# A change to a kernel

A Trainium2 kernel in raw Bass for eight cores. Each change is traced through the code before it is run; then its result is given, and at the end why.

## The inputs

From the reference program:

~~~python
kernel_name = 'mk_conv_preact_d4_conv_nhwc256_r4_4f69e1'
~~~

The reference program's inputs, by name, type and shape, before any split over the cores:

~~~text
x: float32 [2, 64, 64, 64]
L0_conv_kernel: float32 [3, 3, 2, 32, 64]
L0_conv_bias: float32 [64]
L1_conv_W: float32 [64, 64]
L2_conv_W: float32 [64, 64]
L3_conv_W_in: float32 [256, 64]
L3_conv_conv_w: float32 [128, 1, 4]
L3_conv_conv_b: float32 [128]
L3_conv_W_out: float32 [64, 128]
~~~

## The kernel

This version passes the check below. Parts that the changes do not touch are left out, as marked.

~~~python
from contextlib import ExitStack
import concourse.bass as bass
from concourse import mybir
F32 = mybir.dt.float32
F16 = mybir.dt.float16
U32 = mybir.dt.uint32
ALU = mybir.AluOpType
ACT = mybir.ActivationFunctionType
CORES = 8
B, IMG, C = 2, 64, 64
SHARES = CORES // B
T = IMG * IMG
HALVES = 2
HC = HALVES * C
HT = T // HALVES
HROWS = IMG // HALVES
QT = T // SHARES
SEAMS = SHARES
CTX = C // 2
LAYERS = 2
BANK = 512
CHUNKS = HT // BANK
TILES = T // 128
HTILES = HT // 128
DI = 128
TAPS = 4
GN_EPS = 1e-5
SIM_EPS = 1e-12
XN_SCALE = 256.0
P_SCALE = 2.0 ** 14
RELU_SCALE = P_SCALE ** 0.5 / XN_SCALE ** 2
T_SCALE = 16.0
EXPONENT = 0x7F800000
STEP_TILES = 4
GROUPS = T // BANK
PCOLS = STEP_TILES * BANK
COLUMNS = 2
QUAD = 32
QUADS = 128 // QUAD
def blocks_in_order():
    order = []
    for g in range(0, GROUPS, COLUMNS):
        own = range(g, g + COLUMNS)
        inner = [(a, q) for a in own for q in own if q <= a]
        if g:
            inner.sort(key=lambda block: block[0] == block[1])
            order += inner + [(a, q) for a in range(g + COLUMNS, GROUPS) for q in own]
        else:
            order += [(a, q) for q in own for a in range(q, CHUNKS)]
            order += [(a, q) for a in range(CHUNKS, GROUPS) for q in own]
    return order
BLOCKS = blocks_in_order()
STEPS = len(BLOCKS)
QUARTERED = [step for step, (a, g) in enumerate(BLOCKS) if a == g and COLUMNS <= g < GROUPS - COLUMNS]
TURNED = [step for step, (a, g) in enumerate(BLOCKS) if a != g or step in QUARTERED]
HALF_BANK = BANK // 2
HALF_TILES = STEP_TILES // 2
QUARTER = HALF_TILES * HALF_BANK
QUARTERED_COLS = PCOLS - QUARTER
AHEAD, MORE_AHEAD = 2, 3
TURN_LAG = 2
R_SLOTS, P_SLOTS, Q_SLOTS, TURN_SLOTS = 3, 4, 3, 4
PAIRS = (0, 2)
Y_BANKS, Z_BANKS = (4, 5), (6, 7)
PARTIALS = [(g, a) for g in range(0, GROUPS, COLUMNS) for a in range(g + COLUMNS, GROUPS)]
def is_turned(step):
    return step in TURNED
def columns_of(step, tile):
    return HALF_BANK if step in QUARTERED and tile < HALF_TILES else BANK
def tiles_of(weights, step, e):
    if step not in QUARTERED:
        return weights[:, e * 2 * BANK:(e + 1) * 2 * BANK].rearrange("p (z c n) -> p z c n", z=HALF_TILES, c=2)
    if e == 0:
        return weights[:, 0:QUARTER].rearrange("p (z c n) -> p z c n", z=HALF_TILES, c=1)
    return weights[:, QUARTER:QUARTERED_COLS].rearrange("p (c z n) -> p z c n", z=HALF_TILES, c=2)
def made_cols(step):
    return slice(0, QUARTERED_COLS if step in QUARTERED else PCOLS)
def turned_before(step):
    return sum(k < step for k in TURNED)
def similar_until(step):
    return min(step + AHEAD + (step >= MORE_AHEAD), STEPS - 1) + 1
def squared_by_dve(step):
    return step == 0
def steps_done(kind, layer, step, others=False):
    return sum((kind(i) != others) * (layer + (i <= step)) for i in range(STEPS))
def partial_of(step):
    a, g = BLOCKS[step]
    first = g - g % COLUMNS
    return PARTIALS.index((first, a)) if a >= first + COLUMNS else None
def sum_order():
    order = []
    for step in range(STEPS + TURN_LAG):
        if is_turned(step - TURN_LAG):
            a, g = BLOCKS[step - TURN_LAG]
            n = partial_of(step - TURN_LAG)
            order.append(("turned", step - TURN_LAG, ("y", a) if n is None else ("z", n)))
        if step < STEPS:
            order.append(("direct", step, ("y", BLOCKS[step][1])))
    return order
SUMS = sum_order()
FIRST_SUM = {to: (kind, step) for kind, step, to in reversed(SUMS)}
LAST_SUM = {to: (kind, step) for kind, step, to in SUMS}
EMPTIED = [[] for _ in range(STEPS)]
for kind, step, to in SUMS:
    if LAST_SUM[to] == (kind, step):
        EMPTIED[min(step + (TURN_LAG if kind == "turned" else 0) + 1, STEPS - 1)].append(to)
def group_of(to):
    return PARTIALS[to[1]][1] if to[0] == "z" else to[1]
LAST_TO = ("y", GROUPS - 1)
LAST_BANKS = (Y_BANKS[(GROUPS - 1) % len(Y_BANKS)], PAIRS[0])
LAST_ADDED = {group_of(to): to for added in EMPTIED for to in added}
FIRST_KEYS = {a: step for step, (a, g) in reversed(list(enumerate(BLOCKS)))}
FIRST_QUERIES = {g: step for step, (a, g) in reversed(list(enumerate(BLOCKS)))}
NORMED = (3, 2, 0, 1)
VALUES_ORDER = (3, 2, 0, 1)
SQUARED_BY_ACT = (slice(0, BANK), slice(BANK, 2 * BANK), slice(2 * BANK, 2 * BANK + BANK // 2))
SQUARED_BY_DVE = (slice(3 * BANK, HT), slice(2 * BANK + BANK // 2, 3 * BANK))
LOW_AHEAD_OF_POOL = 2
SPREAD_BANKS = (4, 5)
VBATCH = 4
VALUE_BATCHES = HTILES // VBATCH
ROWS = BANK // IMG
LEAD = TAPS
STRIP_ROWS = HROWS + 2
TAP_ROWS = {0: 0, 2: CTX, 1: 2 * CTX}
CENTRE_ROW = 3 * CTX
NORM_PACK = 4
LAST_ROW = (HTILES // NORM_PACK - 1) * HALVES
CONST_WIDTHS = (128, HC, 128, LAST_ROW + 32, SEAMS)
START_WARM = 13
STRIPS_SHARED = 2
PLACED_WIDTHS = (3 * C, LAYERS * HC, 1)
WARM_PRODUCTS = ((0, 8), (10, 3), (6, 8), (10, 12))
OWN = 4
PIECE = QT // OWN
def half_of(h):
    return slice(h * C, (h + 1) * C)
def chunk(n):
    return slice(n * BANK, (n + 1) * BANK)
SHARED_COLS = [chunk(n) for n in range(CHUNKS - 1)] + [
    slice(HT - BANK, HT - BANK // 2), slice(HT - BANK // 2, HT)]
WITHIN_HALVES = (slice(0, BANK // 2), slice(BANK // 2, BANK))
SPARE_BANK = 5
def conv_bank(n, within):
    return SPARE_BANK if n == CHUNKS - 1 and within.start >= BANK // 2 else n
def own_piece(n):
    return slice(n * PIECE, (n + 1) * PIECE)
def strip_part(n):
    return 0 if n == 0 else n * ROWS + 2, (n + 1) * ROWS + 2
STRIP_INNER = slice(1, IMG - 1)
STRIP_EDGES = (
# ... lines 152 to 156 left out
    def __init__(self, eng, sem):
        self.eng, self.sem, self.n = eng, sem, 0
    def link(self, ins):
        self.n += 1
        ins.then_inc(self.sem, 1)
        self.eng.wait_ge(self.sem, self.n)
def build(nc, x, x_strips, constants, placed_weights, w_in, dw_w, dw_b, w_out, out):
    with ExitStack() as ctx:
        def sb(name, shape, dt=F32):
            return ctx.enter_context(nc.sbuf_tensor(name, shape, dt))
        def sem(name):
            return ctx.enter_context(nc.semaphore(name))
        X = sb("X", [HC, HT])
        Xn = sb("Xn", [HC, HT])
        Hn, Hsq = sb("Hn", [HC, HT]), sb("Hsq", [HC, HT])
        XS = sb("XS", [128, T], F16)
        XR = sb("XR", [128, T], F16)
        consts = sb("consts", [128, sum(CONST_WIDTHS)])
        starts = [sum(CONST_WIDTHS[:i]) for i in range(len(CONST_WIDTHS))]
        ident, quad_mean, strip_mean, tile_rows, mask = (
            consts[:, a:a + n] for a, n in zip(starts, CONST_WIDTHS))
# ... lines 178 to 202 left out
        w_outT = sb("w_outT", [DI, C])
        bn = sb("bn", [HC, len(SHARED_COLS), 6])
        mv = sb("mv", [HC, 2])
        gmean = sb("gmean", [HC, 1])
# ... lines 207 to 218 left out
        TW = sb("TW", [128, HALVES, HTILES, C])
# ... lines 220 to 228 left out
        before = sb("before", [HC, TAPS - 1])
# ... lines 230 to 233 left out
        PS = ctx.enter_context(nc.psum_tensor("PS", [128, 8, BANK], F32))
        def value_sums(v):
            return PS[:, v, :].rearrange("p (k h d) -> p h k d", h=HALVES, d=C)
# ... lines 237 to 257 left out
        keys_moved = [sem(f"keys{i}_moved") for i in range(CHUNKS)]
        queries_moved = [None] + [sem(f"queries{i}_moved") for i in range(1, GROUPS)]
        t_ready, tw_ready = sem("t_ready"), sem("tw_ready")
        s_ready, relu_done, sq_done, whole_ready, quads_turned, pv_done, turned_used, x_added, y_used, z_used = (
            sem(n) for n in ("s_ready", "relu_done", "sq_done", "whole_ready", "quads_turned", "pv_done", "turned_used",
                             "x_added", "y_used", "z_used"))
        last_half_summed = sem("last_half_summed")
        turned = [sem(f"turned{i}") for i in range(TURN_SLOTS)]
        def wait_squared(eng, layer, step):
            if squared_by_dve(step):
                eng.wait_ge(whole_ready, steps_done(squared_by_dve, layer, step))
            else:
                eng.wait_ge(sq_done, steps_done(squared_by_dve, layer, step, others=True))
        def nth_turned(layer, step):
            return layer * len(TURNED) + turned_before(step)
        def wait_turned(eng, n):
            eng.wait_ge(turned[n % TURN_SLOTS], 16 * QUADS * (n // TURN_SLOTS + 1))
        def wait_weights_used(eng, layer, step):
            if is_turned(step):
                eng.wait_ge(quads_turned, nth_turned(layer, step) + 1)
            eng.wait_ge(pv_done, layer * STEPS + step + 1)
        def wait_summed(eng, layer, to):
            kind, step = LAST_SUM[to]
            if kind == "turned":
                eng.wait_ge(turned_used, nth_turned(layer, step) + 1)
            else:
                eng.wait_ge(pv_done, layer * STEPS + step + 1)
# ... lines 285 to 291 left out
        def _(sp):
# ... lines 293 to 295 left out
            for n in range(CHUNKS):
                first, end = strip_part(n)
                sp.dma_start(strips[:, :, first:end, :], x_strips[:, :, first:end, :]).then_inc(strip_loaded[n], 16)
                if n == 0:
                    sp.dma_start(placed[:], placed_weights).then_inc(placed_loaded, 16)
# ... lines 301 to 304 left out
            for layer in range(LAYERS):
                for i in range(1, CHUNKS):
                    own = chunk(i)
                    sp.wait_ge(lo_ready[0], layer * CHUNKS + i + 1)
                    sp.dma_start(XR[C:HC, own], XS[0:C, own]).then_inc(queries_moved[i], 16)
                    sp.dma_start(XR[0:C, own], XS[C:HC, own]).then_inc(queries_moved[i], 16)
                for i in range(CHUNKS):
                    cols = chunk(CHUNKS + i)
# ... lines 313 to 332 left out
        def _(pool):
# ... lines 334 to 347 left out
            nc.gpsimd.tensor_tensor(w_sq[:], w_diag, w_diag, ALU.mult).then_inc(wsq_ready, 1)
            rows = half_of(1)
            for layer in range(LAYERS):
                pool.wait_ge(lo_ready[0], layer * CHUNKS + LOW_AHEAD_OF_POOL)
                for i in range(CHUNKS):
# ... lines 353 to 357 left out
                    nc.gpsimd.tensor_tensor(XS[rows, at], Xn[rows, cols], XR[rows, at], ALU.subtract).then_inc(
                        lo_ready[1], 1)
            other = half_of(1)
            pool.wait_ge(norm_ready, LAYERS + 2)
            nc.gpsimd.tensor_scalar(before[other, :], X[other, HT - (TAPS - 1):HT], gmean[other, 0:1], rstd[other, 0:1],
                                    ALU.subtract, ALU.mult).then_inc(before_normed, 1)
            pool.wait_ge(before_normed, 1)
            nc.gpsimd.tensor_scalar(seq[0:C, 1:LEAD - 1], before[other, 1:TAPS - 1], mask[other, 0:1], None,
                                    ALU.mult).then_inc(before_ready, 1)
            nc.gpsimd.tensor_scalar(seq[C:2 * C, 1:LEAD], before[other, :], mask[other, 0:1], None,
                                    ALU.mult).then_inc(before_ready, 1)
        @block.scalar
        def _(act):
            def group_std(done):
                act.wait_ge(gmean_ready, done)
                nc.scalar.activation(dev2[:], PS[:, 6, 0:1], ACT.Square, bias=mv[:, 0:1], scale=-1.0).then_inc(dev2_ready, 1)
                act.wait_ge(gvar_ready, done)
                nc.scalar.activation(gstd[:], PS[:, 4, 0:1], ACT.Sqrt, bias=eps[:]).then_inc(std_ready, 1)
# ... lines 376 to 379 left out
            for n in range(CHUNKS):
                act.wait_ge(strip_loaded[n], 16)
                first, end = strip_part(n)
                for h in range(1 if n < STRIPS_SHARED else 0, HALVES):
                    part = strip[h][:, first:end, STRIP_INNER]
                    ins = nc.scalar.activation(part, part, ACT.Identity, bias=nshift[:], scale=rstd[:])
                ins.then_inc(strip_act_ready, 1)
            act.wait_ge(wstd_in, 1)
            nc.scalar.activation(w_pow[:], w_pow[:], ACT.Sqrt).then_inc(wstd_ready, 1)
            for layer in range(LAYERS):
                if layer == 1:
                    act.wait_ge(wtapsT_ready, 1)
                    nc.scalar.activation(w_taps[:].rearrange("p s d -> p (s d)"), PS[:, 3, 0:2 * DI], ACT.Copy)
                    nc.scalar.activation(gate_t[:], PS[0:C, 3, 2 * DI:3 * DI], ACT.Copy)
                    for half in (half_of(0), half_of(1)):
                        nc.scalar.activation(gate_hi[half, :], PS[0:C, 3, 2 * DI:3 * DI], ACT.Copy)
                    nc.scalar.activation(w_outT[:], PS[:, 3, 3 * DI:3 * DI + C], ACT.Copy).then_inc(w_last_ready, 1)
# ... lines 397 to 408 left out
                def high_part(i):
                    act.wait_ge(xn_ready, layer * CHUNKS + i + 1)
                    cols = chunk(i)
                    nc.scalar.activation(XS[0:C, cols], Xn[0:C, cols], ACT.Copy).then_inc(hi_ready[0], 1)
                    if i == 0:
                        nc.scalar.activation(XR[C:HC, cols], Xn[0:C, cols], ACT.Copy).then_inc(first_hi_crossed, 1)
                def relu(step, parts=range(2)):
                    at = layer * STEPS + step
                    if at >= R_SLOTS:
                        wait_squared(act, *divmod(at - R_SLOTS, STEPS))
                    for e in parts:
                        bank = PAIRS[(at * 2 + e) % len(PAIRS)]
                        act.wait_ge(s_ready, at * 2 + e + 1)
                        cols = columns_of(step, e * HALF_TILES)
                        nc.scalar.activation(tiles_of(Rr[at % R_SLOTS], step, e),
                                             PS[:, bank:bank + 2, 0:cols].rearrange("p z (c n) -> p z c n", n=HALF_BANK),
                                             ACT.Relu, scale=RELU_SCALE).then_inc(relu_done, 1)
                def square(step):
                    at = layer * STEPS + step
                    act.wait_ge(relu_done, at * 2 + 2)
                    if at >= P_SLOTS:
                        wait_weights_used(act, *divmod(at - P_SLOTS, STEPS))
                    cols = made_cols(step)
                    nc.scalar.activation(Pp[at % P_SLOTS][:, cols], Rr[at % R_SLOTS][:, cols], ACT.Square).then_inc(sq_done, 1)
# ... lines 433 to 437 left out
                for step in range(STEPS):
                    if step + 1 < STEPS:
                        relu(step + 1)
                    if not squared_by_dve(step):
                        square(step)
            group_std(LAYERS + 2)
            nc.scalar.activation(unread[:], eps[:], ACT.Silu)
            act.wait_ge(norm_ready, LAYERS + 2)
            own = half_of(0)
            for n in range(OWN):
                nc.scalar.activation(seq[C:2 * C, LEAD + n * PIECE:LEAD + (n + 1) * PIECE], X[own, own_piece(n)],
                                     ACT.Identity, bias=nshift[own, :], scale=rstd[own, :]).then_inc(seq_second_ready, 1)
            for n in range(OWN):
                act.wait_ge(uz_ready, n + 1)
# ... lines 452 to 455 left out
        def _(dve):
# ... lines 457 to 461 left out
            link(ins)
            def group_norm(done, mean_column=0, entries=len(SHARED_COLS)):
                nc.vector.bn_aggr(mv[:], bn[:, 0:entries, :].rearrange("p n s -> p (n s)")).then_inc(stats_ready, 1)
                dve.wait_ge(dev2_ready, done)
                nc.vector.tensor_copy(gmean[:], PS[:, 6, mean_column:mean_column + 1])
                dve.wait_ge(std_ready, done)
                nc.vector.reciprocal(rstd0[:], gstd[:])
                link(nc.vector.tensor_scalar(gvar[:], PS[:, 4, 0:1], GN_EPS, None, ALU.add))
                nc.vector.scalar_tensor_tensor(out=newton[:], in0=rstd0[:], scalar=rstd0[:, 0:1], in1=gvar[:],
                                               op0=ALU.mult, op1=ALU.mult)
                nc.vector.tensor_scalar(rhalf[:], rstd0[:], -0.5, None, ALU.mult)
                link(nc.vector.scalar_tensor_tensor(out=mhalf[:], in0=gmean[:], scalar=0.5, in1=rstd0[:],
                                                    op0=ALU.mult, op1=ALU.mult))
# ... lines 475 to 478 left out
            def normalised(out_, in_, rows):
                return nc.vector.tensor_scalar(out_, in_, gmean[rows, 0:1], rstd[rows, 0:1], ALU.subtract, ALU.mult)
            def normalise_strips(n):
                dve.wait_ge(strip_loaded[n], 16)
                first, end = strip_part(n)
                if n < STRIPS_SHARED:
                    part = strip[0][:, first:end, STRIP_INNER]
                    normalised(part, part, slice(0, HC))
                for rows, edge in STRIP_EDGES:
                    part = strips[rows, :, first:end, edge]
                    ins = normalised(part, part, rows)
                ins.then_inc(strip_dve_ready, 1)
            def add_conv(n, cols):
                within = slice(cols.start - n * BANK, cols.stop - n * BANK)
                nc.vector.scalar_tensor_tensor(out=X[:, cols], in0=PS[:, conv_bank(n, within), within],
                                               scalar=conv_bias, in1=X[:, cols], op0=ALU.add,
                                               op1=ALU.add).then_inc(x_updated, 1)
            def scale_value_weights():
                flat = "p l n -> p (l n)"
                dve.wait_ge(wnorm_ready, 1)
                nc.vector.tensor_scalar(w_pow[:].rearrange(flat), PS[:, 4, 0:LAYERS * HC], 1e-30, None,
                                        ALU.max).then_inc(wstd_in, 1)
                dve.wait_ge(wstd_ready, 1)
                bits = w_pow[:].rearrange(flat).bitcast(U32)
                link(nc.vector.tensor_scalar(bits, bits, EXPONENT, None, ALU.bitwise_and))
                mirrored = w_sq[:].rearrange(flat).bitcast(U32)
                link(nc.vector.tensor_scalar(mirrored, bits, EXPONENT, None, ALU.bitwise_xor))
                nc.vector.scalar_tensor_tensor(out=w_scaled[:], in0=w_diag, scalar=T_SCALE / 2, in1=w_sq[:],
                                               op0=ALU.mult, op1=ALU.mult).then_inc(wscaled_ready, 1)
            def output_scales():
                dve.wait_ge(wscaled_ready, 1)
                for l in range(LAYERS):
                    ins = nc.vector.scalar_tensor_tensor(out=w_sq[:, l, :], in0=w_pow[:, l, :],
                                                         scalar=1.0 / (T_SCALE * P_SCALE), in1=ident,
                                                         op0=ALU.mult, op1=ALU.mult)
                link(ins)
                link(nc.vector.tensor_reduce(out=y_unscale[:], in_=w_sq[:], axis=mybir.AxisListType.X, op=ALU.add))
            def last_weights():
                dve.wait_ge(ssm_w_loaded, 16 * 4)
                for i in range(TAPS):
                    ins = nc.vector.tensor_scalar(w_taps_nat[:, i, :], w_in_nat[:, 0, :], dw[:, TAPS - 1 - i:TAPS - i], None,
                                                  ALU.mult)
                ins.then_inc(wtaps_ready, 1)
                gate = w_in_nat[:, 1, :]
                link(nc.vector.scalar_tensor_tensor(out=gate_abs[:], in0=gate, scalar=-1.0, in1=gate, op0=ALU.mult,
                                                    op1=ALU.max))
                link(nc.vector.tensor_reduce(out=gate_max[:], in_=gate_abs[:], axis=mybir.AxisListType.X, op=ALU.max))
                link(nc.vector.tensor_scalar(gate_pow[:], gate_max[:], 1e-30, None, ALU.max))
                bits = gate_pow[:].bitcast(U32)
                link(nc.vector.tensor_scalar(bits, bits, EXPONENT, None, ALU.bitwise_and))
                link(nc.vector.reciprocal(gate_inv[:], gate_pow[:]))
                nc.vector.tensor_scalar(gate_unscale[:], gate_pow[:], 1.0 / (T_SCALE * XN_SCALE), None, ALU.mult)
                nc.vector.tensor_scalar(gate_nat[:], gate, gate_inv[:, 0:1], T_SCALE, ALU.mult, ALU.mult).then_inc(
                    wgate_ready, 1)
            def split_gate():
                dve.wait_ge(w_last_ready, 1)
                for half in (half_of(0), half_of(1)):
                    nc.vector.tensor_tensor(gate_lo[half, :], gate_t[:], gate_hi[0:C, :], ALU.subtract).then_inc(
                        gate_lo_ready, 1)
# ... lines 538 to 551 left out
            for layer in range(LAYERS):
                group_norm(layer + 2)
                dve.wait_ge(norm_ready, layer + 2)
                for n, i in enumerate(NORMED):
                    if n == CHUNKS - 1:
                        dve.wait_ge(n2_ready, layer + 1)
                        nc.vector.tensor_scalar(n2[:], PS[:, 7, 0:128], SIM_EPS, None, ALU.max).then_inc(n2max_ready, 1)
                    normalised(Hn[:, chunk(i)], X[:, chunk(i)], slice(0, HC)).then_inc(h_ready, 1)
                    if n < len(SQUARED_BY_DVE):
                        cols = SQUARED_BY_DVE[n]
                        dve.wait_ge(h_ready, layer * len(NORMED) + n + 1)
                        nc.vector.tensor_tensor(Hsq[:, cols], Hn[:, cols], Hn[:, cols], ALU.mult).then_inc(hsq_dve_ready, 1)
                dve.wait_ge(nrm_ready, layer + 1)
# ... lines 565 to 570 left out
                def unit_vectors(i):
                    dve.wait_ge(bc_ready, layer * CHUNKS + i + 1)
                    cols = chunk(i)
                    nc.vector.tensor_tensor(Xn[:, cols], PS[:, SPREAD_BANKS[i % 2], :], Hn[:, cols], ALU.mult).then_inc(
                        xn_ready, 1)
                def low_part(i):
                    rows, cols = half_of(0), chunk(i)
                    dve.wait_ge(hi_ready[0], layer * CHUNKS + i + 1)
                    nc.vector.tensor_tensor(XS[C:HC, cols], Xn[rows, cols], XS[rows, cols], ALU.subtract).then_inc(
                        lo_ready[0], 1)
                    if i == 0:
                        dve.wait_ge(lo_ready[0], layer * CHUNKS + 1)
                        nc.vector.tensor_copy(XR[rows, cols], XS[C:HC, cols]).then_inc(first_lo_crossed, 1)
# ... lines 584 to 589 left out
                def turn_quads(step):
                    at, n = layer * STEPS + step, nth_turned(layer, step)
                    wait_squared(dve, layer, step)
                    if n >= Q_SLOTS:
                        wait_turned(dve, n - Q_SLOTS)
                    tiles, first = (HALF_TILES, QUARTER) if step in QUARTERED else (STEP_TILES, 0)
                    squares = tiles * tiles * 128
                    nc.vector.transpose(
                        Pq[n % Q_SLOTS][:, 0:squares].rearrange("p (b j k r) -> p k j b r", b=QUADS, j=tiles, k=tiles),
                        Pp[at % P_SLOTS][:, first:first + squares].rearrange("p (k j r b) -> p k j b r", k=tiles, j=tiles,
                                                                             b=QUADS)
                    ).then_inc(quads_turned, 1)
                def whole_square(step):
                    at = layer * STEPS + step
                    dve.wait_ge(relu_done, at * 2 + 2)
                    if at >= P_SLOTS:
                        wait_weights_used(dve, *divmod(at - P_SLOTS, STEPS))
                    cols = made_cols(step)
                    relu = Rr[at % R_SLOTS][:, cols]
                    nc.vector.tensor_tensor(Pp[at % P_SLOTS][:, cols], relu, relu, ALU.mult).then_inc(whole_ready, 1)
                def add_to_image(group, bank, freed, part, within=slice(0, BANK)):
                    nonlocal added
                    first = group % CHUNKS * BANK
                    rows, cols = half_of(group // CHUNKS), slice(first + within.start, first + within.stop)
                    dve.wait_ge(x_added, added)
                    ins = nc.vector.scalar_tensor_tensor(
                        out=X[rows, cols], in0=PS[part * C:(part + 1) * C, bank, within],
                        scalar=y_unscale[rows, layer:layer + 1], in1=X[rows, cols], op0=ALU.mult, op1=ALU.add)
                    ins.then_inc(x_added, 1)
                    added += 1
                    if part and freed is not None:
                        dve.wait_ge(x_added, added)
                        dve.sem_inc(freed, 1)
                def add_sums(group):
                    wait_summed(dve, layer, ("y", group))
                    for part in range(2):
                        add_to_image(group, Y_BANKS[group % len(Y_BANKS)], y_used, part)
                def add_partial(n):
                    wait_summed(dve, layer, ("z", n))
                    for part in range(2):
                        add_to_image(PARTIALS[n][1], Z_BANKS[n % len(Z_BANKS)], z_used, part)
                def statistics(n):
                    return nc.vector.bn_stats(bn[:, n, :], X[:, SHARED_COLS[n]])
                def add_last_halves():
                    for n, within in enumerate(WITHIN_HALVES):
                        if n == 0:
                            dve.wait_ge(last_half_summed, layer + 1)
                        else:
                            dve.wait_ge(turned_used, (layer + 1) * len(TURNED))
                        for part in range(2):
                            add_to_image(GROUPS - 1, LAST_BANKS[n], y_used if n else None, part, within)
                        dve.wait_ge(x_added, added)
                        ins = statistics(CHUNKS - 1 + n)
                    return ins
                for step in range(STEPS):
                    if squared_by_dve(step):
                        whole_square(step)
                    if is_turned(step):
                        turn_quads(step)
                    if (layer, step) == (0, 1):
                        output_scales()
                    if (layer, step) == (0, 16):
                        last_weights()
                    if (layer, step) == (1, 6):
                        split_gate()
                    for to in EMPTIED[step]:
                        group = group_of(to)
                        if to == LAST_TO:
                            link(add_last_halves())
                            continue
                        if to[0] == "z":
                            add_partial(to[1])
                        else:
                            add_sums(group)
                        if group >= CHUNKS and LAST_ADDED[group] == to:
                            dve.wait_ge(x_added, added)
                            statistics(group - CHUNKS)
            group_norm(LAYERS + 2)
            dve.wait_ge(norm_ready, LAYERS + 2)
            own = half_of(0)
            for n in range(OWN):
                at = LEAD - 1 + n * PIECE
                normalised(seq[0:C, at:at + PIECE], X[own, own_piece(n)], own).then_inc(seq_first_ready, 1)
            for n in range(OWN):
                tokens = seq[0:C, LEAD - 1 + n * PIECE:LEAD - 1 + (n + 1) * PIECE]
                dve.wait_ge(seq_first_ready, n + 1)
                nc.vector.tensor_scalar(Hs[0:C, own_piece(n)], tokens, XN_SCALE, None, ALU.mult).then_inc(h_hi_ready, 1)
                dve.wait_ge(h_hi_ready, n + 1)
                nc.vector.scalar_tensor_tensor(out=Hs[C:2 * C, own_piece(n)], in0=tokens, scalar=XN_SCALE,
                                               in1=Hs[0:C, own_piece(n)], op0=ALU.mult, op1=ALU.subtract).then_inc(
                    h_lo_ready, 1)
            def into_image(n):
                dve.wait_ge(o_ready, n + 1)
                nc.vector.tensor_tensor(X[own, own_piece(n)], PS[0:C, 4 + n, 0:PIECE], X[own, own_piece(n)],
                                        ALU.add).then_inc(x_final, 1)
            for n in range(OWN):
# ... lines 686 to 692 left out
        def _(pe):
            mm = nc.tensor.matmul
            def keep_warm(products):
                for _ in range(products):
                    mm(PS[:, 7, 0:128], ones[:], ones[:], start=True, stop=True)
            def group_means(done, means=quad_mean):
                keep_warm(WARM_PRODUCTS[done - 1][0])
                pe.wait_ge(stats_ready, done)
                ins = mm(PS[:, 6, 0:1], quad_mean, mv[:, 0:1], start=True, stop=True)
                if means is not quad_mean:
                    ins = mm(PS[:, 6, 1:2], means, mv[:, 0:1], start=True, stop=True)
                ins.then_inc(gmean_ready, 1)
                mm(PS[:, 4, 0:1], means, mv[:, 1:2], start=True, stop=False)
                pe.wait_ge(dev2_ready, done)
                mm(PS[:, 4, 0:1], means, dev2[:], start=False, stop=True).then_inc(gvar_ready, 1)
                keep_warm(WARM_PRODUCTS[done - 1][1])
# ... lines 709 to 713 left out
            for n in range(CHUNKS):
# ... lines 715 to 720 left out
                def operand(h, ky, cols):
                    first = n * ROWS + ky + cols.start // IMG
                    return strip[h][:, first:first + (cols.stop - cols.start) // IMG, :].rearrange("p r w -> p (r w)")
                def taps(h, ky, cols, weights, start=False, stop=False):
                    return mm(PS[half_of(h), conv_bank(n, cols), cols], weights, operand(h, ky, cols), start=start, stop=stop)
                for cols in [slice(0, BANK)] if n < CHUNKS - 1 else WITHIN_HALVES:
                    touched = slice(max(beside.start, cols.start), min(beside.stop, cols.stop))
                    untouched = slice(max(rest.start, cols.start), min(rest.stop, cols.stop))
                    for h in range(HALVES):
                        taps(h, 1, cols, conv_w[:, 1, :], start=True)
# ... lines 731 to 744 left out
            def transpose_last_weights():
                pe.wait_ge(wtaps_ready, 1)
                for s in range(2):
                    nc.tensor.transpose(PS[:, 3, s * DI:(s + 1) * DI],
                                        w_taps_nat[:, 2 * s:2 * s + 2, :].rearrange("d t c -> d (t c)"), ident)
                pe.wait_ge(wgate_ready, 1)
                nc.tensor.transpose(PS[0:C, 3, 2 * DI:3 * DI], gate_nat[:], ident)
                nc.tensor.transpose(PS[:, 3, 3 * DI:3 * DI + C], w_out_nat[:], ident[0:C, 0:C]).then_inc(
                    wtapsT_ready, 1)
            for layer in range(LAYERS):
# ... lines 755 to 757 left out
                def values(v):
                    for i in range(VBATCH):
                        k = v * VBATCH + i
                        ins = mm(PS[:, v, i * HC:(i + 1) * HC],
                                 Hn[:, k * 128:(k + 1) * 128], w_scaled[:, layer, :], start=True, stop=True)
                    ins.then_inc(t_ready, 1)
                def spread(i):
                    if i >= 2:
                        pe.wait_ge(xn_ready, layer * CHUNKS + i - 1)
                    for k in range(STEP_TILES):
                        ins = mm(PS[:, SPREAD_BANKS[i % 2], k * 128:(k + 1) * 128], row_of[:, i * STEP_TILES + k, :], inv[:],
                                 start=True, stop=True)
                    ins.then_inc(bc_ready, 1)
# ... lines 771 to 774 left out
                def wait_normed(v):
                    pe.wait_ge(h_ready, layer * len(NORMED) + NORMED.index(v) + 1)
                def squared_norms(cols, start=False, stop=False):
                    for k in range(cols.start // 128, cols.stop // 128):
                        at = LAST_ROW - k // NORM_PACK * HALVES
                        rows = slice(k % NORM_PACK * 32, (k % NORM_PACK + 1) * 32)
                        ins = mm(PS[rows, 7, 0:128], tile_rows[:, at:at + 32], Hsq[:, k * 128:(k + 1) * 128],
                                 start=start, stop=stop)
                    return ins
# ... lines 784 to 788 left out
                for n in range(2):
                    pe.wait_ge(hsq_ready, layer * len(SQUARED_BY_ACT) + n + 1)
                    squared_norms(SQUARED_BY_ACT[n], start=(n == 0))
                pe.wait_ge(hsq_dve_ready, layer * len(SQUARED_BY_DVE) + 1)
                squared_norms(SQUARED_BY_DVE[0])
                pe.wait_ge(hsq_ready, (layer + 1) * len(SQUARED_BY_ACT))
                squared_norms(SQUARED_BY_ACT[2], stop=True)
                pe.wait_ge(hsq_dve_ready, (layer + 1) * len(SQUARED_BY_DVE))
                squared_norms(SQUARED_BY_DVE[1], stop=True).then_inc(n2_ready, 1)
                for v in other_values:
# ... lines 799 to 803 left out
                def similarities(step):
                    a, g = BLOCKS[step]
                    at = layer * STEPS + step
                    if step == FIRST_KEYS[a]:
                        half, i = divmod(a, CHUNKS)
                        pe.wait_ge(lo_ready[half], layer * CHUNKS + i + 1)
                        if half == 1:
                            pe.wait_ge(keys_moved[i], (layer + 1) * 16)
                    if step == FIRST_QUERIES[g]:
                        if g == 0:
                            pe.wait_ge(first_hi_crossed, layer + 1)
                            pe.wait_ge(first_lo_crossed, layer + 1)
                        else:
                            pe.wait_ge(queries_moved[g], (layer + 1) * (32 if g < CHUNKS else 16))
                    for jj in range(STEP_TILES):
                        pair = at * 2 + jj // 2
                        bank = PAIRS[pair % len(PAIRS)] + jj % 2
                        if jj % 2 == 0 and step * 2 + jj // 2 >= len(PAIRS):
                            pe.wait_ge(relu_done, pair - len(PAIRS) + 1)
                        if step == 0 and jj == 0:
                            pe.wait_ge(tw_ready, (layer + 1) * VALUE_BATCHES)
                        j = a * STEP_TILES + jj
                        keys, cols = XS[:, j * 128:(j + 1) * 128], columns_of(step, jj)
                        queries = slice(g * BANK, g * BANK + cols)
                        mm(PS[:, bank, 0:cols], keys, XS[:, queries], start=True, stop=False)
                        ins = mm(PS[:, bank, 0:cols], keys, XR[:, queries], start=False, stop=True)
                        if jj % 2 == 1:
                            ins.then_inc(s_ready, 1)
                def values_of(group, tile):
                    return divmod(group * STEP_TILES + tile, HTILES)
                def wait_bank(kind, step, to):
                    if FIRST_SUM[to] != (kind, step):
                        return
                    if to[0] == "z":
                        n = layer * len(PARTIALS) + to[1]
                        if n >= len(Z_BANKS):
                            pe.wait_ge(z_used, n - len(Z_BANKS) + 1)
                    else:
                        n = layer * GROUPS + to[1]
                        if n >= len(Y_BANKS):
                            pe.wait_ge(y_used, n - len(Y_BANKS) + 1)
                def weighted_sums(step):
                    a, g = BLOCKS[step]
                    at, to = layer * STEPS + step, ("y", g)
                    wait_squared(pe, layer, step)
                    if step == 0:
                        pe.wait_ge(xn_ready, (layer + 1) * CHUNKS)
                    wait_bank("direct", step, to)
                    first, last = FIRST_SUM[to] == ("direct", step), LAST_SUM[to] == ("direct", step)
                    for nth, jj in enumerate([2, 3, 0, 1] if step in QUARTERED else range(STEP_TILES)):
                        half, tile = values_of(a, jj)
                        sums = PS[half_of(jj % 2), Y_BANKS[g % len(Y_BANKS)], 0:columns_of(step, jj)]
                        ins = mm(sums.rearrange("p (c n) -> p c n", n=HALF_BANK), TW[:, half, tile, :],
                                 tiles_of(Pp[at % P_SLOTS], step, jj // HALF_TILES)[:, jj % HALF_TILES], start=(first and nth < 2),
                                 stop=(last and nth >= STEP_TILES - 2))
                    ins.then_inc(pv_done, 1)
                def turned_sums(step):
                    a, g = BLOCKS[step]
                    n, partial = nth_turned(layer, step), partial_of(step)
                    to = ("y", a) if partial is None else ("z", partial)
                    bank = Y_BANKS[a % len(Y_BANKS)] if partial is None else Z_BANKS[partial % len(Z_BANKS)]
                    wait_turned(pe, n)
                    wait_bank("turned", step, to)
                    first, last = FIRST_SUM[to] == ("turned", step), LAST_SUM[to] == ("turned", step)
                    tiles = HALF_TILES if step in QUARTERED else STEP_TILES
                    cols = slice(BANK - tiles * 128, BANK)
                    for jj in range(tiles):
                        half, tile = values_of(g, jj)
                        keys = Pt[n % TURN_SLOTS][:, 0:tiles * tiles * 128].rearrange(
                            "p (q j k r) -> p j k q r", q=QUADS, j=tiles, r=QUAD)[:, jj]
                        ins = mm(PS[half_of(jj % 2), bank, cols].rearrange("p (k q r) -> p k q r", q=QUADS, r=QUAD),
                                 TW[:, half, tile, :], keys, start=(first and jj < 2), stop=(last and jj >= tiles - 2))
                    ins.then_inc(turned_used, 1)
                def last_sums():
                    turned_step, step = STEPS - 1 - TURN_LAG, STEPS - 1
                    n, at = nth_turned(layer, turned_step), layer * STEPS + step
                    wait_bank("turned", turned_step, LAST_TO)
                    wait_squared(pe, layer, step)
                    pe.wait_ge(relu_done, (layer + 1) * STEPS * 2)
                    for bank, cols in zip(LAST_BANKS, WITHIN_HALVES):
                        for jj in range(STEP_TILES):
                            half, tile = values_of(BLOCKS[step][0], jj)
                            ins = mm(PS[half_of(jj % 2), bank, cols], TW[:, half, tile, :],
                                     Pp[at % P_SLOTS][:, jj * BANK + cols.start:jj * BANK + cols.stop], start=(jj < 2),
                                     stop=False)
                    ins.then_inc(pv_done, 1)
                    wait_turned(pe, n)
                    tiles = BANK // HALVES // 128
                    for half_bank, (bank, cols) in enumerate(zip(LAST_BANKS, WITHIN_HALVES)):
                        for jj in range(STEP_TILES):
                            half, tile = values_of(BLOCKS[turned_step][1], jj)
                            keys = Pt[n % TURN_SLOTS].rearrange(
                                "p (q j k r) -> p j k q r", q=QUADS, j=STEP_TILES, r=QUAD)[:, jj]
                            ins = mm(PS[half_of(jj % 2), bank, cols].rearrange("p (k q r) -> p k q r", q=QUADS, r=QUAD),
                                     TW[:, half, tile, :], keys[:, half_bank * tiles:(half_bank + 1) * tiles],
                                     start=False, stop=(jj >= STEP_TILES - 2))
                        ins.then_inc(turned_used if half_bank else last_half_summed, 1)
                for step in range(STEPS - 1):
                    for similar in range(similar_until(step - 1) if step else 0, similar_until(step)):
                        similarities(similar)
                    if is_turned(step - TURN_LAG):
                        turned_sums(step - TURN_LAG)
                    weighted_sums(step)
                last_sums()
                pe.wait_ge(z_used, (layer + 1) * len(PARTIALS))
            group_means(LAYERS + 2)
            pe.wait_ge(w_last_ready, 1)
            pe.wait_ge(gate_lo_ready, 2)
            pe.wait_ge(before_ready, 2)
            def out_product(n):
                pe.wait_ge(gated_ready, n + 1)
                mm(PS[0:C, 4 + n, 0:PIECE], w_outT[:], Yg[n], start=True, stop=True).then_inc(o_ready, 1)
            for n in range(OWN):
                pe.wait_ge(seq_first_ready, n + 1)
                pe.wait_ge(seq_second_ready, n + 1)
                at = LEAD - 1 + n * PIECE
                for s in range(2):
                    mm(PS[:, n, 0:PIECE], w_taps[:, s, :], seq[:, at - 2 * s:at - 2 * s + PIECE], start=(s == 0),
                       stop=(s == 1))
                pe.wait_ge(h_lo_ready, n + 1)
                mm(PS[:, n, PIECE:2 * PIECE], gate_hi[:], Hs[:, own_piece(n)], start=True, stop=False)
                mm(PS[:, n, PIECE:2 * PIECE], gate_lo[:], Hs[:, own_piece(n)], start=False, stop=True).then_inc(uz_ready, 1)
                if n >= 2:
                    out_product(n - 2)
            for n in range(OWN - 2, OWN):
                out_product(n)
_WEIGHTS = ['L3_conv_W_in', 'L3_conv_conv_w', 'L3_conv_conv_b', 'L3_conv_W_out']
def kernel(**inputs):
    import numpy as _np
    import concourse.bacc as _bacc
    from concourse import mybir as _mybir
    from concourse.bass_utils import run_bass_kernel_spmd as _run
    x = _np.asarray(inputs["x"])
    turn = IMG // SHARES
    weights = {f"in_{name}_dram": _np.ascontiguousarray(inputs[name]) for name in _WEIGHTS}
    group_of = _np.arange(HC) % C // 2
    strip_group = _np.concatenate([_np.arange(CTX)] * 3 + [_np.arange(CTX, C)]) // 2
    fixed = [_np.eye(128, dtype=x.dtype)]
    fixed += [((group_of[:, None] == to[None, :]) / 4).astype(x.dtype) for to in (group_of, strip_group)]
    fixed += [(_np.arange(HC)[:, None] // C + LAST_ROW == _np.arange(LAST_ROW + 32)[None, :]).astype(x.dtype)]
    conv_k, conv_b, *sim_w = (_np.asarray(inputs[name]) for name in (
        "L0_conv_kernel", "L0_conv_bias", "L1_conv_W", "L2_conv_W"))
# ... lines 946 to 952 left out
    for l, w in enumerate(sim_w):
        for h in range(HALVES):
            diagonal[half_of(h), l, half_of(h)] = w
    bias = _np.concatenate([conv_b] * HALVES)[:, None]
    placed = _np.concatenate([taps.reshape(128, -1), diagonal.reshape(HC, -1), bias], axis=1).astype(x.dtype)
    cores = []
    for core in range(CORES):
# ... lines 960 to 976 left out
    args = [nc.dram_tensor(name, a.shape, _mybir.dt.from_np(a.dtype), kind="ExternalInput").ap()
            for name, a in cores[0].items()]
    args.append(nc.dram_tensor("out_0_dram", (C, QT), _mybir.dt.float32, kind="ExternalOutput").ap())
# ... lines 980 to 984 left out
~~~

## The check

Each version is built for the chip and then run in the instruction-level simulator with its race detector on. The run must end, and the outputs must be finite and agree with the reference within bounds. A version can fail by a data race, a semaphore race, a deadlock, NaN or inf, wrong values, a read of memory that it has not written, or a refusal by the build. The simulator fills memory that was never written with NaN and refuses most reads of bytes that still belong to an earlier tile.

## Change 1, to the kernel above

~~~diff
--- before.py
+++ after.py
@@ -37,6 +37,7 @@
 COLUMNS = 2
 QUAD = 32
 QUADS = 128 // QUAD
+LATER_GROUPS = {2: (6, 7, 4, 5), 4: (7, 6), 6: ()}
 def blocks_in_order():
     order = []
     for g in range(0, GROUPS, COLUMNS):
@@ -44,7 +45,7 @@
         inner = [(a, q) for a in own for q in own if q <= a]
         if g:
             inner.sort(key=lambda block: block[0] == block[1])
-            order += inner + [(a, q) for a in range(g + COLUMNS, GROUPS) for q in own]
+            order += inner + [(a, q) for a in LATER_GROUPS[g] for q in own]
         else:
             order += [(a, q) for q in own for a in range(q, CHUNKS)]
             order += [(a, q) for a in range(CHUNKS, GROUPS) for q in own]
@@ -61,8 +62,9 @@
 TURN_LAG = 2
 R_SLOTS, P_SLOTS, Q_SLOTS, TURN_SLOTS = 3, 4, 3, 4
 PAIRS = (0, 2)
-Y_BANKS, Z_BANKS = (4, 5), (6, 7)
-PARTIALS = [(g, a) for g in range(0, GROUPS, COLUMNS) for a in range(g + COLUMNS, GROUPS)]
+PARTIALS = [(0, a) for a in range(COLUMNS, GROUPS)] + [(2, 6), (2, 7), (4, 7)]
+Y_BANKS = (4, 5, 4, 5, 6, 7, 4, 5)
+Z_BANKS = (6, 7, 6, 7, 6, 7, 6, 7, 5)
 def is_turned(step):
     return step in TURNED
 def columns_of(step, tile):
@@ -86,7 +88,7 @@
 def partial_of(step):
     a, g = BLOCKS[step]
     first = g - g % COLUMNS
-    return PARTIALS.index((first, a)) if a >= first + COLUMNS else None
+    return PARTIALS.index((first, a)) if (first, a) in PARTIALS else None
 def sum_order():
     order = []
     for step in range(STEPS + TURN_LAG):
@@ -107,8 +109,14 @@
 def group_of(to):
     return PARTIALS[to[1]][1] if to[0] == "z" else to[1]
 LAST_TO = ("y", GROUPS - 1)
-LAST_BANKS = (Y_BANKS[(GROUPS - 1) % len(Y_BANKS)], PAIRS[0])
+LAST_BANKS = (Y_BANKS[GROUPS - 1], PAIRS[0])
 LAST_ADDED = {group_of(to): to for added in EMPTIED for to in added}
+def bank_of(to):
+    return (Z_BANKS if to[0] == "z" else Y_BANKS)[to[1]]
+def bank_user_before(to):
+    earlier = [other for other in FIRST_SUM if bank_of(other) == bank_of(to) and
+               SUMS.index((*FIRST_SUM[other], other)) < SUMS.index((*FIRST_SUM[to], to))]
+    return max(earlier, key=lambda other: SUMS.index((*FIRST_SUM[other], other)), default=None)
 FIRST_KEYS = {a: step for step, (a, g) in reversed(list(enumerate(BLOCKS)))}
 FIRST_QUERIES = {g: step for step, (a, g) in reversed(list(enumerate(BLOCKS)))}
 NORMED = (3, 2, 0, 1)
@@ -623,11 +631,11 @@
                 def add_sums(group):
                     wait_summed(dve, layer, ("y", group))
                     for part in range(2):
-                        add_to_image(group, Y_BANKS[group % len(Y_BANKS)], y_used, part)
+                        add_to_image(group, Y_BANKS[group], y_used, part)
                 def add_partial(n):
                     wait_summed(dve, layer, ("z", n))
                     for part in range(2):
-                        add_to_image(PARTIALS[n][1], Z_BANKS[n % len(Z_BANKS)], z_used, part)
+                        add_to_image(PARTIALS[n][1], Z_BANKS[n], z_used, part)
                 def statistics(n):
                     return nc.vector.bn_stats(bn[:, n, :], X[:, SHARED_COLS[n]])
                 def add_last_halves():
@@ -834,14 +842,13 @@
                 def wait_bank(kind, step, to):
                     if FIRST_SUM[to] != (kind, step):
                         return
-                    if to[0] == "z":
-                        n = layer * len(PARTIALS) + to[1]
-                        if n >= len(Z_BANKS):
-                            pe.wait_ge(z_used, n - len(Z_BANKS) + 1)
-                    else:
-                        n = layer * GROUPS + to[1]
-                        if n >= len(Y_BANKS):
-                            pe.wait_ge(y_used, n - len(Y_BANKS) + 1)
+                    earlier = bank_user_before(to)
+                    if earlier is not None:
+                        kind, n = earlier
+                        pe.wait_ge(*((z_used, layer * len(PARTIALS) + n + 1) if kind == "z" else
+                                     (y_used, layer * GROUPS + n + 1)))
+                    elif layer:
+                        pe.wait_ge(y_used, layer * GROUPS)
                 def weighted_sums(step):
                     a, g = BLOCKS[step]
                     at, to = layer * STEPS + step, ("y", g)
@@ -852,7 +859,7 @@
                     first, last = FIRST_SUM[to] == ("direct", step), LAST_SUM[to] == ("direct", step)
                     for nth, jj in enumerate([2, 3, 0, 1] if step in QUARTERED else range(STEP_TILES)):
                         half, tile = values_of(a, jj)
-                        sums = PS[half_of(jj % 2), Y_BANKS[g % len(Y_BANKS)], 0:columns_of(step, jj)]
+                        sums = PS[half_of(jj % 2), Y_BANKS[g], 0:columns_of(step, jj)]
                         ins = mm(sums.rearrange("p (c n) -> p c n", n=HALF_BANK), TW[:, half, tile, :],
                                  tiles_of(Pp[at % P_SLOTS], step, jj // HALF_TILES)[:, jj % HALF_TILES], start=(first and nth < 2),
                                  stop=(last and nth >= STEP_TILES - 2))
@@ -861,7 +868,7 @@
                     a, g = BLOCKS[step]
                     n, partial = nth_turned(layer, step), partial_of(step)
                     to = ("y", a) if partial is None else ("z", partial)
-                    bank = Y_BANKS[a % len(Y_BANKS)] if partial is None else Z_BANKS[partial % len(Z_BANKS)]
+                    bank = bank_of(to)
                     wait_turned(pe, n)
                     wait_bank("turned", step, to)
                     first, last = FIRST_SUM[to] == ("turned", step), LAST_SUM[to] == ("turned", step)
~~~

### Trace

1. Hunks in order.
 - `LATER_GROUPS`: new order of the non-inner blocks in columns 2, 4 and 6.
 - `PARTIALS`: 12 entries become 9. `Y_BANKS` and `Z_BANKS` become tables per group and per partial, over PSUM banks 4 to 7.
 - `partial_of`: membership test. (2,4), (2,5) and (4,6) now add directly into y4, y5 and y6.
 - `LAST_BANKS`, `bank_of`, `bank_user_before`: bank lookup and predecessor.
 - `add_sums`, `add_partial`: DVE reads through the tables.
 - `wait_bank`: PE waits on `z_used` or `y_used` of the predecessor; in layer 1 a bank's first user waits for `y_used` 8.
 - `weighted_sums`, `turned_sums`: PE bank lookup.

2. Block order. Steps 0-14 cover queries 0 and 1. Then 15 (3,2), 16 (2,2), 17 (3,3), 18 (6,2), 19 (6,3), 20 (7,2), 21 (7,3), 22 (4,2), 23 (4,3), 24 (5,2), 25 (5,3), 26 (5,4), 27 (4,4), 28 (5,5), 29 (7,4), 30 (7,5), 31 (6,4), 32 (6,5), 33 (7,6), 34 (6,6), 35 (7,7). STEPS is 36 as before. Every block of the old list is present once. Steps 0, 4, 34 and 35 are not turned, so 32 are.

3. Does `last_sums` still fit? Step 33 is (7,6). `partial_of` looks for (6,7), finds none, and the target is y7. Other blocks with a=7 go to z5, z7 (2,7) and z8 (4,7). So y7 receives only turned 33 and direct 35, which is what `last_sums` writes with `start=(jj < 2)` into banks 5 and 0. It fits.

4. Bank occupancy by trip of `sum_order` (turned step-2, then direct step):
 - Bank 4: y0 0-13, y2 15-24, y6 33-34.
 - Bank 5: y1 3-14, y3 17-25, z8 31-32, y7 in `last_sums`.
 - Bank 6: z0 4-7, z2 9-10, z4 13-14, z6 20-21, y4 24-31.
 - Bank 7: z1 5-8, z3 11-12, z5 15-16, z7 22-23, y5 26-32.
 No two intervals overlap, so no `start=True` clears a live group. First sums are unquartered full-bank blocks: y2 by direct 15, y3 by turned 15, y4 by turned 22, y5 by turned 24, y6 by turned 31. Each opens all 512 columns in both partition halves.

5. Do the counters identify the predecessor? `y_used` and `z_used` count in drain order. `EMPTIED`: z0 8, z1 9, z2 11, z3 13, y0 14, z4 and y1 15, z5 17, z6 22, z7 24, y2 25, y3 26, y4 32, z8 and y5 33, y6 and y7 35. Both sequences rise by index, so `n + 1` means item n. y7 increments `y_used` once, through `y_used if n else None`, so a layer adds 8 and 9.

6. Deadlock? Trip 24 has PE wait `z_used` 7 for y4. DVE gives it in step 22, after turning step 22 and after `turned_used` for step 19 (trip 21). PE needs turned 22 anyway. Trip 26 needs `z_used` 8, from DVE step 24, whose sums ended in trip 23. z8 at trip 31 needs `y_used` 4, from step 26. y6 needs only `y_used` 3. y7 needs `z_used` 9, from DVE step 33; that needs square 33, whose similarities were issued by trip 30 (`similar_until(30)` is 34). No cycle.

7. Layer 1's first users y0, y1, z0 and z1 wait `y_used` 8. Bank 6's last layer-0 user y4 and bank 7's y5 are covered for those sums. But are there PE writes to banks 6 and 7 that do not go through `wait_bank`?

8. There are. `keep_warm` does `mm(PS[:, 7, 0:128], ones[:], ones[:], start=True, stop=True)`. `group_means` calls `keep_warm(WARM_PRODUCTS[done - 1][0])` ahead of `pe.wait_ge(stats_ready, done)`. After layer 1, `group_means(LAYERS + 2)` has done=4, so 10 products go to bank 7 before the statistics wait. What guards them is `pe.wait_ge(z_used, (layer + 1) * len(PARTIALS))`, now 18. Formerly bank 7 held only z sums, so that wait closed the access. Now bank 7's final holder is y5, which counts on `y_used`.

9. Does `z_used` 18 imply y5 was read? `EMPTIED[33]` is filled in SUMS order. Trip 32 lists turned 30 (z8) before direct 32 (y5), so the list is [z8, y5]. DVE runs `add_partial(8)`, ending with `dve.sem_inc(freed, 1)` that makes `z_used` 18, and only afterwards `add_sums(5)`, reading `PS[0:64, 7, :]` and `PS[64:128, 7, :]`. So the wait is met before the reads are issued.

10. Could another PE wait cover y5's reads?
 - `wait_bank("turned", 33, LAST_TO)`: predecessor z8, again `z_used` 18.
 - `wait_squared(pe, 1, 35)` and `relu_done`: ACT increments. ACT's square 35 waits weights used at step 31, on `quads_turned` and `pv_done`; nothing from DVE after step 33's adds.
 - `wait_turned(pe, n)` for step 33: DVE's transpose of step 33 precedes its `EMPTIED[33]` work, and steps 34 and 35 have no transpose.
 - `y_used`: PE's last wait on it is for y6, value 8+3, long before y5's 8+6.
 None orders y5's read before the warm products. The turning DMA's lines are left out, but its data comes from that transpose.

11. In time, y5's two reads follow z8's release, while PE has 16 half-bank products of `last_sums` and its waits to go through. Physical overlap may be avoided, but nothing enforces it. The Trainium skill's "PSUM — Partial Sum Buffer" calls for semaphore guards by bank and quadrant, and says that a TensorE write with a VectorE read on one bank and quadrant is an error. Here the columns 0:128 overlap outright.

12. The same at the end of layer 0: the call of `group_means` inside the layer loop is left out, so nothing is claimed there; the printed final call suffices.

13. Other banks at the layer end. Bank 6: y4 is drained in step 32, before z8, so `z_used` covers it. Bank 4 (y6) and bank 5 (y7) are next written after `stats_ready`, which follows all drains. These close.

14. Statistics: `LAST_ADDED` is y4, y5 and y6 for groups 4, 5 and 6. Groups 0, 1 and 2 sharing their columns finished by step 25. `bn_stats` sees final data.

15. Weighing: schedule, accumulation, counters and progress hold. The fault is the missing order between DVE's y5 read of bank 7 and PE's warm products, left because the layer-end guard counts only z drains. The values would probably survive the simulated timing, so the first failure is the race detector's report.

Verdict before the run: it fails with a data race (chance of passing: 12 in 100).

### Result

The version failed with a data race.

~~~text
PsumBankConflict: PSUM bank conflict (core 0): PE WRITE(PS) and the earlier DVE READ(PS) both use PSUM bank 7, partitions 0-31, and nothing orders them: the earlier instruction is DVE instruction #148 and engine PE is only synchronized with DVE instructions through #147.
Prior Instruction I-1645 : DVE TensorScalarPtr wait:S[x_added]>=28 out=[dt.float32@X_set+131584:[[2048, 64], [1, 512]]] in=[dt.float32@PS_set+3584:[[4096, 64], [1, 512]], dt.float32@y_unscale_set+128:[[2, 64], [1, 1]], dt.float32@X_set+131584:[[2048, 64], [1, 512]]] op0=AluOpType.mult reverse0=False op1=AluOpType.add reverse1=False apply_transpose=False is_tensor_scalar_addr=False is_scalar_tensor_tensor=True is_tensor_tensor_scan=False negate_second_output=False  update:S[x_added]++1
Current Instruction I-2922 :  PE Matmult out=[dt.float32@PS_set+3584:[[4096, 128], [1, 128]]] in=[dt.float32@ones_set:[[128, 128], [1, 128]], dt.float32@ones_set:[[128, 128], [1, 128]]] start_tensor_calc=True stop_tensor_calc=True tile_size=(128, 128) tile_position=(0, 0) 
~~~

## Trying a fix

Steps 8 to 10 found it: DVE #148, waiting `x_added` 28, is y5's first bank 7 read in layer 0; PE, synchronized through #147, starts a warm product, likely from the left-out layer call. The layer-end guard must also count y5, item six of `y_used`.

~~~diff
--- before.py
+++ after.py
@@ -914,4 +914,5 @@
                 last_sums()
                 pe.wait_ge(z_used, (layer + 1) * len(PARTIALS))
+                pe.wait_ge(y_used, layer * GROUPS + GROUPS - 2)
             group_means(LAYERS + 2)
             pe.wait_ge(w_last_ready, 1)
~~~

`y_used` reaches `layer * GROUPS + 6` only after both of y5's reads, because DVE waits for `x_added` before its increment; every later bank 7 write then follows them, in both layers. DVE needs only sums that PE has already issued, so no cycle arises. The increments of y6 and y7 follow the counted ones in DVE order. The remaining risk is a fault elsewhere in the new bank tables that this report hid, though the recounted intervals and drains show none. Chance of passing: 90 in 100.

The patched version passed the check.

The run confirms that the added `y_used` wait closes the reported race and leaves no other failure in the check; the patched version was not run on a chip. It cures the fault: PE's next bank 7 write waits for both of y5's reads. The `z_used` wait before it now adds no order, since DVE releases z8 before y5. The call in the layer loop that issues the warm product is among the left-out lines, so that source was a guess; the message's write of `ones` products to bank 7, columns 0 to 127, matches what `keep_warm` issues.

## Why change 1 failed

The rule comes from the message and from the Trainium skill's "PSUM — Partial Sum Buffer": PE and DVE accesses to one bank and quadrant need ordering. Before the change, z sums were the last drained users of bank 7, so the layer-end wait on their drain counter protected the warm-up writes. On a chip an overlap raises PSUM_COLLISION and can give wrong data. Whether the two accesses overlap in time on a chip was not measured.

The trace in hindsight. The verdict was right. Step 8 found the stale guard, step 9 decided it, and step 10 ruled out the other PE waits; these three hold. They argued the end of layer 1, with `z_used` 18; the message reports the same race one layer earlier, with 9. Step 12 claimed nothing there because the call in the layer loop is left out; the result shows that the race exists there too. The timing remarks in steps 11 and 15 were guesses and remain untested. The pass of the patched version fits steps 3 to 7 and 13 on banks, counters and progress.

To carry over. When PSUM banks are reassigned between two kinds of sums with separate drain counters, recheck every wait that guards a bank outside the new lookup, including scratch writes such as warm-up products. Ask whether its counter still counts the bank's last reader.
